# Transformer layer with differential attention and shared plus routed experts

A Trainium2 kernel in raw Bass, and a series of changes to it. Each change is traced through the code, then its result is given.

The kernel runs eight batches of 256 tokens through differential attention, a norm, a shared and routed expert MLP, and a second norm. Iteration `i` does the attention of batch `i`, prepares batch `i + 1`, runs the MLP of batch `i - 1` and finishes batch `i - 2`; the last two batches finish in a tail after the loop. Queries and keys are split into three bf16 parts, go through DRAM in `scratch`, and come back as stacks whose partitions hold six part pairings. Eight PSUM tensors of 512 fp32 columns (`ring`, `ybank`, `misc`, `ff`) take the matmul results, and `xz` holds three batches of residual rows. Every engine has its own instruction stream, and counted semaphores order all accesses between engines and between dependent vector instructions.

## The inputs

The reference program's inputs, by name, type and shape:

~~~text
L0_attn_x: float32 [8, 256, 256]
L0_attn_Wq1: float32 [256, 256]
L0_attn_Wq2: float32 [256, 256]
L0_attn_Wk: float32 [256, 256]
L0_attn_Wv: float32 [256, 256]
L0_attn_Wlam: float32 [256, 16]
L0_attn_Wo: float32 [256, 256]
L0_ffn_router_weight: float32 [8, 256]
L0_ffn_sh_gate: float32 [1024, 256]
L0_ffn_sh_up: float32 [1024, 256]
L0_ffn_sh_down: float32 [256, 1024]
L0_ffn_r_gate: float32 [128, 256]
L0_ffn_r_up: float32 [128, 256]
L0_ffn_r_down: float32 [256, 128]
~~~

## The kernel

This version passes the check below. Parts that the changes do not touch are left out, as marked.

~~~python
from contextlib import ExitStack
import concourse.bass as bass
from concourse import mybir
P = 128
B, T, D = 8, 256, 256
HEADS = 16
HEAD_DIM = D // HEADS
QHEADS = 2 * HEADS
INTER, MOE_INTER, ROUTED = 1024, 128, 8
TT = T // P
DK = D // P
FF_UNITS = (INTER + MOE_INTER) // P
SHARED_UNITS = INTER // P
QK_BLOCKS = 3 * D // P
Q_BLOCKS = 2 * D // P
QK_JOBS = QK_BLOCKS // 2
Q_JOBS = Q_BLOCKS // 2
BLOCK_HEADS = P // HEAD_DIM
PROJ_COLS = 4 * D + HEADS
Q_PARTS = (0, 0, 0, 1, 1, 2)
K_PARTS = (0, 1, 2, 0, 1, 0)
SLOTS = len(Q_PARTS)
K_RUNS = ((5, 1), (3, 2), (0, 3))
STACK_LOADS = SLOTS + len(K_RUNS)
STACK_ROWS = SLOTS * HEAD_DIM
MAX_PARTS = 2
GROUPS = 8
CONSTS = 6
ROUTER_STEPS = 5
NEWTON = 3
LN_STEPS = 2 * TT + 3 + (TT + 1) * NEWTON
NORM1_STEPS = LN_STEPS + 1
V_COLS = 32
RING = 3
STACKS = 2
X_SLOTS = 3
REST_SLOTS = 2
HALF = P // 2
Q_TILES = T // HALF
KEY_BLOCKS = D // P
S_TILE_HEADS = (8, 4, 2, 2)
S_JOBS = tuple((i, j) for i, heads in enumerate(S_TILE_HEADS) for j in range(HEADS // heads))
S_UNITS = len(S_JOBS)
T_UNITS = 3 * GROUPS
DOWN_CHUNKS = 4
QK_AT = (3, 6, 10)
X1T_AT, ROUTER_AT, LOGIT_AT = 11, 15, 19
SHARED_AT, ROUTED_AT = (1, 5, 8, 12), 18
FF_FIRST, FF_MAX, FF_Y0, FF_Y1 = 0, range(1, 4), 7, 8
FF_SCORES = {1: 4, 3: 5, 5: 6}
PROJ_CHUNKS = QK_JOBS + 1
W_PROJ = PROJ_CHUNKS
W_OUT = W_PROJ + 1
W_ROUTER = W_OUT + 1
SCALE = float(HEAD_DIM) ** -0.5
NEG = -3.0e38
EPS = 1e-5
RSQRT_SEED = float(0x5F3759DF - 0x400000)
# ... lines 59 to 62 left out
ALU = mybir.AluOpType
ACT = mybir.ActivationFunctionType
AX_X = mybir.AxisListType.X
def build_layer(nc, x, xT, w_proj, w_out, w_gu, w_down, w_router, out):
    with ExitStack() as ctx:
        def sb(name, shape, dt=F32):
            return ctx.enter_context(nc.sbuf_tensor(name, shape, dt))
        def sem(name):
            return ctx.enter_context(nc.semaphore(name))
        scratch = nc.dram_tensor("qk_parts_dram", [3, HEAD_DIM, BLOCK_HEADS, QK_JOBS, 2 * T], BF16, kind="Internal").ap()
# ... lines 73 to 115 left out
        gu_cols = 2 * FF_UNITS * P
        yv_cols = GROUPS * T
        GU_PIECES = ((1, slice(0, gu_cols), prob_flat[:, DK * PROJ_COLS:DK * PROJ_COLS + gu_cols]),
                     (0, slice(0, yv_cols), yv[:, :, :].rearrange("p g t -> p (g t)")),
                     (0, slice(yv_cols, gu_cols), mlp_out[:, RING, 0:gu_cols - yv_cols]))
        DOWN_PIECES = ((slice(0, RING), mlp_out[:, 0:RING, :]), (slice(RING, 2 * RING), gate_t[:, :, :]),
                       (slice(2 * RING, FF_UNITS), h_full[:, :, :]))
        W_GATE_UP = len(GU_PIECES)
        W_DOWN = W_GATE_UP + len(DOWN_PIECES)
        def proj_chunk(c):
            return slice(c * 2 * P, (c + 1) * 2 * P if c < QK_JOBS else PROJ_COLS)
        ring = [ctx.enter_context(nc.psum_tensor(f"ring{k}", [P, 512], F32)) for k in range(RING)]
        ybank = [ctx.enter_context(nc.psum_tensor(f"ybank{k}", [P, 512], F32)) for k in range(2)]
        misc = ctx.enter_context(nc.psum_tensor("misc", [P, 512], F32))
        ff = [ctx.enter_context(nc.psum_tensor(f"ff{k}", [P, 512], F32)) for k in range(2)]
        xt_loaded, x_loaded = sem("xt_loaded"), sem("x_loaded")
        wp_loaded = [sem(f"wp{c}_loaded") for c in range(PROJ_CHUNKS)]
        wo_loaded, wr_loaded = sem("wo_loaded"), sem("wr_loaded")
        wg_loaded = [sem(f"wg{n}_loaded") for n in range(len(GU_PIECES))]
        wd_loaded = [sem(f"wd{n}_loaded") for n in range(len(DOWN_PIECES))]
        parts_stored = [sem(f"parts{p}_stored") for p in range(3)]
        stack_loaded, max_loaded, out_stored = sem("stack_loaded"), sem("max_loaded"), sem("out_stored")
        consts_made, const_step = sem("consts_made"), sem("const_step")
        w_hi_done, w_lo_done = sem("w_hi_done"), sem("w_lo_done")
        mlp_w_hi_done, mlp_w_lo_done = sem("mlp_w_hi_done"), sem("mlp_w_lo_done")
        xt_hi_done, xt_lo_done = sem("xt_hi_done"), sem("xt_lo_done")
        qk_full, qk_raw_done, qk_h_done, qk_rest_done, qk_m_done, qk_l_done = (sem(n) for n in ("qk_full", "qk_raw_done", "qk_h_done", "qk_rest_done", "qk_m_done", "qk_l_done"))
        v_full, v_copied, v_done = sem("v_full"), sem("v_copied"), sem("v_done")
        s_full, max_done = sem("s_full"), sem("max_done")
        maxT_full, max_h_done, max_l_done = sem("maxT_full"), sem("max_h_done"), sem("max_l_done")
        t_full, exp_done, causal_done, pv_full, yv_done = (sem(n) for n in ("t_full", "exp_done", "causal_done", "pv_full", "yv_done"))
        y1_full, y2_full, y1_done, y2_done, y_done = (sem(n) for n in ("y1_full", "y2_full", "y1_done", "y2_done", "y_done"))
        yT_full, yT_hi_done, yT_lo_done, wo_full, z1_done = (sem(n) for n in ("yT_full", "yT_hi_done", "yT_lo_done", "wo_full", "z1_done"))
        x1_done, x1T_full, x1T_hi_done, x1T_lo_done = (sem(n) for n in ("x1_done", "x1T_full", "x1T_hi_done", "x1T_lo_done"))
        attn_step = sem("attn_step")
        gu_full, gate_th_done, gate_done, h_done, h_hi_done, h_lo_done = (sem(n) for n in ("gu_full", "gate_th_done", "gate_done", "h_done", "h_hi_done", "h_lo_done"))
        logitT_full, logitT_done, logit_full, top_done, top_exp_done = (sem(n) for n in ("logitT_full", "logitT_done", "logit_full", "top_done", "top_exp_done"))
        shared_full, routed_full, z2_shared_done, z2_done, out_done = (sem(n) for n in ("shared_full", "routed_full", "z2_shared_done", "z2_done", "out_done"))
        shared_copied, routed_copied = sem("shared_copied"), sem("routed_copied")
        router_step, norm2_step = sem("router_step"), sem("norm2_step")
        ATTN_STEPS = 1 + 3 * TT + NORM1_STEPS
        def is_first(b):
            return b == 0
        def rest_slot(b, n):
            return rest[:, (b * QK_JOBS + n) % REST_SLOTS, :]
        def s_job(u):
            i, j = S_JOBS[u]
            heads = S_TILE_HEADS[i]
            return i, range(j * heads, (j + 1) * heads), (i + 1) * HALF
        def spot(column):
            return divmod(column, Q_JOBS)
        def psum_order(ap):
            return ap.rearrange("p (h i t) -> p h i t", h=2, i=Q_TILES)
        def part_order(p, n):
            view = "p (i h t) -> p h i t" if n < Q_JOBS else "p (h i t) -> p h i t"
            return parts[:, p, n, :].rearrange(view, h=2, i=Q_TILES)
        def qk_bank(b, n):
            return (ybank[0], ybank[1], misc if is_first(b) else ybank[0])[n]
        block = ctx.enter_context(nc.Block())
        @block.sync
        def _(sp):
            def load_xt(b):
                if not is_first(b):
                    sp.wait_ge(xt_hi_done, b)
                    sp.wait_ge(xt_lo_done, b)
                sp.dma_start(xt_raw[:, :, :], xT[b].rearrange("(k p) t -> p k t", p=P)).then_inc(xt_loaded, 16)
            def store_part(b, n, p):
                sp.wait_ge((qk_h_done, qk_m_done, qk_l_done)[p], b * QK_JOBS + n + 1)
                sp.dma_start(scratch[p].rearrange("d r n t -> r d n t")[:, :, n, :], parts[:, p, n, :]).then_inc(parts_stored[p], 16)
            def store_parts(b, jobs):
                for n in jobs:
                    for p in range(3):
                        store_part(b, n, p)
            def load_stacks(b):
                if b >= STACKS:
                    sp.wait_ge(t_full, (b - STACKS + 1) * T_UNITS)
                for p in range(3):
                    sp.wait_ge(parts_stored[p], (b + 1) * (16 * QK_JOBS))
                    for s in range(SLOTS):
                        if Q_PARTS[s] == p:
                            sp.dma_start(q_stacks[b % STACKS][HEAD_DIM * s:HEAD_DIM * (s + 1), :, :, :], scratch[p, :, :, 0:Q_JOBS, :]).then_inc(stack_loaded, 16)
                    s, count = K_RUNS[p]
                    sp.dma_start(k_stacks[b % STACKS][HEAD_DIM * s:HEAD_DIM * (s + count), :, :, :],
                                 scratch[0:count, :, :, Q_JOBS, :].rearrange("p d r t -> (p d) r t")).then_inc(stack_loaded, 16)
            def load_max(b):
                for p, made in enumerate((max_h_done, max_l_done)):
                    sp.wait_ge(made, b + 1)
                    sp.dma_start(q_stacks[b % STACKS][STACK_ROWS + p:STACK_ROWS + p + 1, :, :, :], max_parts[:, p, :]).then_inc(max_loaded, 16)
            def load_x(b):
                if b >= X_SLOTS:
                    sp.wait_ge(out_stored, (b - X_SLOTS + 1) * 16)
                elif b > 0:
                    sp.wait_ge(w_lo_done, W_ROUTER)
                sp.dma_start(xz[b % X_SLOTS][:, :, :], x[b].rearrange("(t p) d -> p t d", p=P)).then_inc(x_loaded, 16)
            def store_out(b):
                sp.wait_ge(out_done, (b + 1) * TT)
                sp.dma_start(out[b].rearrange("(t p) d -> p t d", p=P), xz[b % X_SLOTS][:, :, :]).then_inc(out_stored, 16)
            def iteration(i, has_next=True, has_last=True):
                load_x(i)
                if has_next:
                    store_parts(i + 1, range(QK_JOBS))
                if i + 2 < B:
                    load_xt(i + 2)
                load_max(i)
                if has_next:
                    load_stacks(i + 1)
                if is_first(i):
                    for n, (units, raw) in enumerate(DOWN_PIECES):
                        sp.dma_start(raw, w_down.rearrange("(n p) d -> p n d", p=P)[:, units, :]).then_inc(wd_loaded[n], 16)
                if has_last:
                    store_out(i - 2)
            load_xt(0)
            for c in range(PROJ_CHUNKS):
                cols = proj_chunk(c)
                sp.dma_start(wp_raw[:, :, cols], w_proj[:, cols].rearrange("(k p) n -> p k n", p=P)).then_inc(wp_loaded[c], 16)
            sp.dma_start(wo_raw, w_out.rearrange("(k p) n -> p k n", p=P)).then_inc(wo_loaded, 16)
            sp.wait_ge(consts_made, 1)
            sp.dma_start(wr_raw[:, :, 0:ROUTED], w_router.rearrange("(k p) n -> p k n", p=P)).then_inc(wr_loaded, 16)
            for n, (k, cols, raw) in enumerate(GU_PIECES):
                sp.dma_start(raw, w_gu[k * P:(k + 1) * P, cols]).then_inc(wg_loaded[n], 16)
            for n, p in ((0, 0), (1, 0), (0, 1), (2, 0), (1, 1), (2, 1), (0, 2), (1, 2), (2, 2)):
                store_part(0, n, p)
            load_xt(1)
            load_stacks(0)
            for i in range(B):
                iteration(i, has_next=i + 1 < B, has_last=i >= 2)
            store_out(B - 2)
            store_out(B - 1)
            sp.wait_ge(out_stored, 16 * B)
        @block.gpsimd
        def _(pool):
            pool.memset(xz[2][:, :, :], 0.0).then_inc(consts_made, 1)
            pool.wait_ge(consts_made, 1)
            for k_stack in k_stacks:
                pool.memset(k_stack[STACK_ROWS:STACK_ROWS + MAX_PARTS, :, :, :], 1.0).then_inc(const_step, 1)
            pool.wait_ge(const_step, STACKS)
            pool.memset(ident[:, :], 0.0).then_inc(const_step, 1)
            pool.memset(ident_b[:, :], 0.0).then_inc(const_step, 1)
            pool.memset(mask_b[:, :], 0.0).then_inc(const_step, 1)
            pool.memset(v_ones[:, :, :, HEAD_DIM:V_COLS], 0.0).then_inc(const_step, 1)
            pool.wait_ge(const_step, STACKS + 4)
            for m in (ident, ident_b):
                pool.affine_select(out=m[:, :], in_=m[:, :], compare_op=ALU.not_equal, fill=1.0, base=0,
                                   pattern=[[-1, P]], channel_multiplier=1).then_inc(consts_made, 1)
# ... lines 260 to 264 left out
            pool.wait_ge(consts_made, CONSTS - 1)
            pool.memset(v_ones[:, :, :, HEAD_DIM:HEAD_DIM + 1], 1.0).then_inc(consts_made, 1)
            def split_xt(b):
                pool.wait_ge(xt_hi_done, b + 1)
                pool.tensor_tensor(xt_lo[:, :, :], xt_raw[:, :, :], xt_hi[:, :, :].bitcast(F32), ALU.subtract).then_inc(xt_lo_done, 1)
            def rest_part(b, n):
                pool.wait_ge(qk_raw_done, (b - 1) * QK_JOBS + n + 1)
                pool.wait_ge(qk_h_done, b * QK_JOBS + n + 1)
                raw = psum_order(rest_slot(b, n))
                pool.tensor_tensor(raw, raw, part_order(0, n), ALU.subtract).then_inc(qk_rest_done, 1)
            def third_part(b, n):
                if not is_first(b):
                    pool.wait_ge(parts_stored[2], b * (16 * QK_JOBS))
                pool.wait_ge(qk_m_done, b * QK_JOBS + n + 1)
                pool.tensor_tensor(part_order(2, n), psum_order(rest_slot(b, n)), part_order(1, n), ALU.subtract).then_inc(qk_l_done, 1)
            def split_weight(n, lo, raw, hi):
                pool.wait_ge(mlp_w_hi_done, n)
                pool.tensor_tensor(lo, raw, hi.bitcast(F32), ALU.subtract).then_inc(mlp_w_lo_done, 1)
            def h_rests(b, units):
                for n in units:
                    pool.wait_ge(h_hi_done, b * FF_UNITS + n + 1)
                    pool.tensor_tensor(h_lo[:, n, :], h_full[:, n % RING, :], h_hi[:, n, :].bitcast(F32),
                                       ALU.subtract).then_inc(h_lo_done, 1)
            def causal(b, groups):
                for g in groups:
                    first = prob[:, g % RING, 0:2, 0:T].rearrange("p x (i c) -> p x i c", i=2)
                    last = prob[:, g % RING, 2, :].rearrange("p (x i c) -> p x i c", x=2, i=2)
                    for units, v in ((2, first), (3, last)):
                        pool.wait_ge(exp_done, b * T_UNITS + 3 * g + units)
                        pool.affine_select(out=v, in_=v, compare_op=ALU.is_ge, fill=0.0, base=0,
                                           pattern=[[0, 2], [HALF, 2], [0, 2], [1, HALF]], channel_multiplier=-1).then_inc(causal_done, 1)
            def add_shared(b):
                z = xz[b % X_SLOTS]
                pool.wait_ge(shared_copied, b + 1)
                pool.tensor_tensor(z[:, :, :], z[:, :, :], shared_out, ALU.add).then_inc(z2_shared_done, 1)
            def add_routed(b):
                z = xz[b % X_SLOTS]
                pool.wait_ge(routed_copied, (b + 1) * TT)
                pool.wait_ge(z2_shared_done, b + 1)
                pool.tensor_tensor(z[:, :, :], z[:, :, :], routed_out, ALU.add).then_inc(z2_done, TT)
            def iteration(i, has_next, has_prev, has_last):
                if has_next:
                    split_xt(i + 1)
                    for n in range(QK_JOBS):
                        rest_part(i + 1, n)
                        third_part(i + 1, n)
                if has_last:
                    add_shared(i - 2)
                    add_routed(i - 2)
                if has_prev:
                    h_rests(i - 1, range(FF_MAX[-1]))
                causal(i, range(0, 1))
                if has_prev:
                    h_rests(i - 1, FF_MAX[-1:])
                for g in range(1, GROUPS):
                    causal(i, range(g, g + 1))
                    if has_prev and g - 1 in FF_SCORES:
                        n = FF_SCORES[g - 1]
                        h_rests(i - 1, range(n, n + 1))
                if has_prev:
                    h_rests(i - 1, range(FF_Y0, FF_UNITS))
                if is_first(i):
                    for n, (units, raw) in enumerate(DOWN_PIECES):
                        split_weight(W_GATE_UP + n + 1, wd_lo[:, units, :], raw, wd_hi[:, units, :])
# ... lines 329 to 334 left out
        def _(act):
            def copy(o, i):
                return nc.scalar.activation(o, i, ACT.Copy)
# ... lines 338 to 354 left out
            def values(b, t):
                act.wait_ge(v_full, b * TT + t + 1)
                copy(v_ones[:, t, :, 0:HEAD_DIM], ring[1 + t][:, 0:D].rearrange("p (h d) -> p h d", h=HEADS)).then_inc(v_copied, 1)
                act.activation(lam_th[:, t, :], ring[1 + t][:, D:D + HEADS], ACT.Tanh, scale=0.5).then_inc(v_done, 1)
            def max_first(b):
                act.wait_ge(maxT_full, b + 1)
# ... lines 361 to 363 left out
            def exps(b, g, units=range(3)):
                for u in units:
                    act.wait_ge(t_full, b * T_UNITS + 3 * g + u + 1)
                    if u == 0 and g >= RING:
                        act.wait_ge(pv_full, b * GROUPS + g - RING + 1)
                    act.activation(prob[:, g % RING, u, :], ring[u][:, :], ACT.Exp, scale=SCALE).then_inc(exp_done, 1)
            def gate_tanh(b, n):
                act.wait_ge(gu_full, b * FF_UNITS + n + 1)
                if is_first(b) and n == 0:
                    act.wait_ge(mlp_w_lo_done, W_DOWN)
                if n >= RING:
                    act.wait_ge(h_done, b * FF_UNITS + n - RING + 1)
                act.activation(gate_t[:, n % RING, :], ff[n % 2][:, 0:T], ACT.Tanh, scale=0.5).then_inc(gate_th_done, 1)
            def h_first(b, n):
                act.wait_ge(h_done, b * FF_UNITS + n + 1)
                copy(h_hi[:, n, :], h_full[:, n % RING, :]).then_inc(h_hi_done, 1)
            def mlp_units(b, units):
# ... lines 381 to 387 left out
            def first_norm(b):
                act.wait_ge(attn_step, (b + 1) * ATTN_STEPS)
                z = xz[b % X_SLOTS]
                for t in range(TT):
                    act.activation(z[:, t, :], z[:, t, :], ACT.Identity, bias=ln_shift[:, t:t + 1],
                                   scale=ln_t[:, 0, 1, t:t + 1]).then_inc(x1_done, 1)
            def x1T_first(b):
                act.wait_ge(x1T_full, b + 1)
# ... lines 396 to 415 left out
            def iteration(i, has_next, has_prev, has_last):
                if has_next:
                    split_xt(i + 1)
                    raw_part(i + 1, 0)
                    first_part(i + 1, 0)
                    second_part(i + 1, 0)
                    raw_part(i + 1, 1)
                    first_part(i + 1, 1)
                if has_prev:
                    first_norm(i - 1)
                if has_next:
                    second_part(i + 1, 1)
                    raw_part(i + 1, 2)
                    first_part(i + 1, 2)
                if has_prev:
                    x1T_first(i - 1)
                if has_next:
                    second_part(i + 1, 2)
                if has_last:
                    copy_shared(i - 2)
                if has_prev:
                    router(i - 1)
                if has_last:
                    scale_routed(i - 2)
                if has_prev:
                    router_exp(i - 1)
                    mlp_units(i - 1, (FF_FIRST,))
                max_first(i)
                if has_prev:
                    mlp_units(i - 1, FF_MAX)
                if is_first(i):
                    act.wait_ge(mlp_w_lo_done, 1)
                exps(i, 0)
                if has_prev:
                    h_first(i - 1, FF_MAX[-1])
                for g in range(1, GROUPS):
                    exps(i, g)
                    if has_prev and g in FF_SCORES:
                        gate_tanh(i - 1, FF_SCORES[g])
                    if has_prev and g - 1 in FF_SCORES:
                        h_first(i - 1, FF_SCORES[g - 1])
                if is_first(i):
                    for n, (units, raw) in enumerate(DOWN_PIECES):
                        split_weight(wd_hi[:, units, :], raw, wd_loaded[n], mlp_w_hi_done)
                if has_prev:
                    gate_tanh(i - 1, FF_Y0)
                    gate_tanh(i - 1, FF_Y1)
                    h_first(i - 1, FF_Y0)
                if has_next:
                    values(i + 1, 0)
                yT_first(i)
                if has_prev:
                    h_first(i - 1, FF_Y1)
                if has_next:
                    values(i + 1, 1)
# ... lines 471 to 500 left out
        def _(pe):
# ... lines 502 to 634 left out
            def x1T_job(b):
# ... lines 636 to 640 left out
                mm.then_inc(x1T_full, 1)
            def gu_units(b, units, router_first=True):
                for n in units:
                    if n == 0:
                        pe.wait_ge(x1T_hi_done, b + 1)
                        pe.wait_ge(x1T_lo_done, b + 1)
                        if router_first:
                            if not is_first(b):
                                pe.wait_ge(routed_copied, b * TT)
                            pe.wait_ge(logitT_done, b + 1)
                    if n == 1:
                        if router_first:
                            pe.wait_ge(top_done, (b + 1) * TT)
                        else:
                            pe.wait_ge(z2_shared_done, b)
                    if n > 1:
                        pe.wait_ge(h_done, b * FF_UNITS + n - 1)
                    if is_first(b) and n == 0:
                        pe.wait_ge(mlp_w_lo_done, W_GATE_UP)
                    for j in range(2):
                        f = slice((2 * n + j) * P, (2 * n + j + 1) * P)
                        for k in range(DK):
                            mm = product(ff[n % 2][:, j * T:(j + 1) * T], wg_hi[:, k, f], wg_lo[:, k, f], x1T_hi[:, k, :], x1T_lo[:, k, :],
                                         k == 0, k == DK - 1)
                    mm.then_inc(gu_full, 1)
            def router_job(b, bank=ff[0]):
                pe.wait_ge(x1T_hi_done, b + 1)
                pe.wait_ge(x1T_lo_done, b + 1)
                if not is_first(b):
                    pe.wait_ge(h_done, b * FF_UNITS)
                else:
                    pe.wait_ge(w_hi_done, W_ROUTER)
# ... lines 673 to 676 left out
            def logit_job(b, bank=ff[1]):
                if not is_first(b) and bank is ff[1]:
                    pe.wait_ge(shared_copied, b)
                pe.wait_ge(logitT_done, b + 1)
                for t in range(TT):
                    mm = pe.transpose(bank[:, t * ROUTED:(t + 1) * ROUTED], logitT[:, t * P:(t + 1) * P], ident[0:ROUTED, 0:ROUTED])
                mm.then_inc(logit_full, 1)
            def down(bank, t, units, first, last):
                for n in units:
                    q = slice(t * P, (t + 1) * P)
                    mm = product(bank[:, t * D:(t + 1) * D], h_hi[:, n, q], h_lo[:, n, q], wd_hi[:, n, :], wd_lo[:, n, :],
                                 n == first, n == last)
                return mm
            def shared_chunk(b, c, bank=ff[1]):
                half = SHARED_UNITS * TT // DOWN_CHUNKS
                t, n = divmod(c * half, SHARED_UNITS)
                if t == 0:
                    pe.wait_ge(h_lo_done, b * FF_UNITS + n + half)
                mm = down(bank, t, range(n, n + half), 0, SHARED_UNITS - 1)
                if c == DOWN_CHUNKS - 1:
                    mm.then_inc(shared_full, 1)
            def routed_job(b, bank=ff[0]):
                if bank is ff[0]:
                    pe.wait_ge(logitT_done, b + 2)
                pe.wait_ge(h_lo_done, (b + 1) * FF_UNITS)
                for t in range(TT):
                    mm = down(bank, t, range(SHARED_UNITS, FF_UNITS), SHARED_UNITS, FF_UNITS - 1)
                mm.then_inc(routed_full, 1)
            def iteration(i, has_next, has_prev, has_last):
                if i == 2:
                    pe.wait_ge(mlp_w_lo_done, W_DOWN)
                pe.wait_ge(stack_loaded, (i + 1) * (16 * STACK_LOADS))
                for u in range(S_UNITS):
                    s_unit(i, u)
                    if has_next and u in QK_AT:
                        qk_job(i + 1, QK_AT.index(u))
                    if has_last and u in SHARED_AT:
                        shared_chunk(i - 2, SHARED_AT.index(u))
                    if has_prev and u == X1T_AT:
                        x1T_job(i - 1)
                    if has_prev and u == ROUTER_AT:
                        router_job(i - 1)
                    if has_last and u == ROUTED_AT:
                        routed_job(i - 2)
                    if has_prev and u == LOGIT_AT:
                        logit_job(i - 1)
                if has_prev:
                    gu_units(i - 1, (FF_FIRST,))
                max_job(i, has_prev)
                if has_prev:
                    gu_units(i - 1, FF_MAX)
                pe.wait_ge(max_loaded, (i + 1) * (16 * MAX_PARTS))
                for g in range(GROUPS + 2):
                    if g < GROUPS:
                        t_group(i, g)
                    if g in FF_SCORES and has_prev:
                        gu_units(i - 1, (FF_SCORES[g],))
                    if g >= 2:
                        pv_group(i, g - 2, has_next)
                y_jobs(i, 0)
                if has_prev:
                    gu_units(i - 1, (FF_Y0,))
                y_jobs(i, 1)
                if has_prev:
                    gu_units(i - 1, (FF_Y1,))
                if has_next:
                    v_job(i + 1, 0)
                yT_job(i)
                if has_next:
                    v_job(i + 1, 1)
                wo_job(i)
# ... lines 748 to 750 left out
            pe.wait_ge(w_lo_done, W_PROJ)
            for t in range(TT):
                v_job(0, t)
            pe.wait_ge(consts_made, CONSTS)
            for i in range(B):
                iteration(i, i + 1 < B, i >= 1, i >= 2)
            for c in range(DOWN_CHUNKS - 1):
                shared_chunk(B - 2, c)
            routed_job(B - 2, ring[1])
            x1T_job(B - 1)
            shared_chunk(B - 2, DOWN_CHUNKS - 1)
            router_job(B - 1, ybank[1])
            gu_units(B - 1, range(0, 1), router_first=False)
            logit_job(B - 1, ybank[0])
            gu_units(B - 1, range(1, FF_UNITS), router_first=False)
            for c in range(DOWN_CHUNKS):
                shared_chunk(B - 1, c, ring[0])
            routed_job(B - 1, ring[2])
        @block.vector
        def _(dve):
            def stepper(semaphore, done):
                count = [done]
                def step(ins):
                    count[0] = count[0] + 1
                    ins.then_inc(semaphore, 1)
                def settle():
                    dve.wait_ge(semaphore, count[0])
                return step, settle
            def norm_stats(which, z, step, settle):
                for t in range(TT):
                    step(dve.bn_stats(ln_stats[:, which, t, :], z[:, t, :]))
            def norm_mean(which, step, settle):
                settle()
# ... lines 784 to 788 left out
            def norm_seed(which, step, settle):
# ... lines 790 to 793 left out
                step(dve.tensor_scalar(ln_t[:, which, 1, :].bitcast(I32), seed, -1.0, RSQRT_SEED, ALU.mult, ALU.add))
            def norm_newton(which, step, settle):
                half_var, r, a = ln_t[:, which, 0, :], ln_t[:, which, 1, :], ln_t[:, which, 2, :]
                settle()
                for t in range(TT):
                    step(dve.scalar_tensor_tensor(a[:, t:t + 1], r[:, t:t + 1], r[:, t:t + 1], half_var[:, t:t + 1], ALU.mult, ALU.mult))
                settle()
                step(dve.scalar_tensor_tensor(r, a, 1.5, r, ALU.subtract, ALU.mult, reverse0=True))
# ... lines 802 to 813 left out
            def split_xt(b):
                dve.wait_ge(xt_hi_done, b + 1)
                dve.tensor_tensor(xt_lo[:, :, :], xt_raw[:, :, :], xt_hi[:, :, :].bitcast(F32), ALU.subtract).then_inc(xt_lo_done, 1)
            def qk_rest(b, n):
                dve.wait_ge(qk_h_done, b * QK_JOBS + n + 1)
                if n >= REST_SLOTS:
                    dve.wait_ge(qk_l_done, n + 1 - REST_SLOTS)
                dve.tensor_tensor(psum_order(rest_slot(b, n)), psum_order(qk_bank(b, n)[:, :]), part_order(0, n), ALU.subtract).then_inc(qk_rest_done, 1)
            def row_max(b, u):
                dve.wait_ge(s_full, b * S_UNITS + u + 1)
                i, columns, keys = s_job(u)
                dve.tensor_reduce(neg_max[:, columns.start:columns.stop, i], ring[u % RING][:, 0:len(columns) * keys].rearrange("p (h k) -> p h k", k=keys),
                                  AX_X, ALU.max,
                                  negate=True).then_inc(max_done, 1)
            def max_second(b):
                dve.wait_ge(max_h_done, b + 1)
                dve.tensor_tensor(max_parts[:, 1, :], misc[0:HEADS * Q_TILES, 0:P], max_parts[:, 0, :], ALU.subtract).then_inc(max_l_done, 1)
            def mlp_unit(b, n):
                dve.wait_ge(gate_th_done, b * FF_UNITS + n + 1)
                dve.scalar_tensor_tensor(gate_t[:, n % RING, :], gate_t[:, n % RING, :], 1.0, ff[n % 2][:, 0:T], ALU.add,
                                         ALU.mult).then_inc(gate_done, 1)
                dve.wait_ge(gate_done, b * FF_UNITS + n + 1)
                if n >= RING:
                    dve.wait_ge(h_lo_done, b * FF_UNITS + n - RING + 1)
                dve.scalar_tensor_tensor(h_full[:, n % RING, :], gate_t[:, n % RING, :], 0.5, ff[n % 2][:, T:2 * T], ALU.mult,
                                         ALU.mult).then_inc(h_done, 1)
            def evacuate_pv(b, g):
                dve.wait_ge(pv_full, b * GROUPS + g + 1)
                dve.tensor_copy(yv[:, g, :], ybank[g % 2][:, 0:T]).then_inc(yv_done, 1)
            def normalize_y(b, t, step, settle):
                def heads(bank):
                    return bank[:, :].rearrange("p (h c) -> p h c", c=V_COLS)
                def wide(r):
                    return r.unsqueeze(2).to_broadcast([P, HEADS, HEAD_DIM])
# ... lines 848 to 854 left out
                dve.tensor_tensor(y1[:, t, :].rearrange(view, h=HEADS), heads(ybank[0])[:, :, 0:HEAD_DIM], wide(recip[:, 0, :]),
                                  ALU.mult).then_inc(y1_done, 1)
                settle()
                dve.wait_ge(y_done, b * TT + t)
                dve.tensor_tensor(y2[:, :].rearrange(view, h=HEADS), heads(ybank[1])[:, :, 0:HEAD_DIM], wide(recip[:, 2, :]),
                                  ALU.mult).then_inc(y2_done, 1)
                dve.wait_ge(y1_done, b * TT + t + 1)
                dve.wait_ge(y2_done, b * TT + t + 1)
                dve.tensor_tensor(y1[:, t, :], y1[:, t, :], y2[:, :], ALU.subtract).then_inc(y_done, 1)
            def yT_second(b):
                dve.wait_ge(yT_hi_done, b + 1)
                dve.tensor_tensor(yT_lo[:, :, :], misc[:, :].rearrange("p (k t) -> p k t", k=DK), yT_hi[:, :, :].bitcast(F32),
                                  ALU.subtract).then_inc(yT_lo_done, 1)
            def add_input(b):
                dve.wait_ge(wo_full, b + 1)
                dve.wait_ge(x_loaded, (b + 1) * 16)
                z = xz[b % X_SLOTS]
                dve.tensor_tensor(z[:, :, :], ybank[0][:, :].rearrange("p (t d) -> p t d", t=TT), z[:, :, :], ALU.add).then_inc(z1_done, 1)
                dve.wait_ge(z1_done, b + 1)
            def x1T_second(b):
                dve.wait_ge(x1T_hi_done, b + 1)
                dve.tensor_tensor(x1T_lo[:, :, :], misc[:, :].rearrange("p (k t) -> p k t", k=DK), x1T_hi[:, :, :].bitcast(F32),
                                  ALU.subtract).then_inc(x1T_lo_done, 1)
            def router_top(b, step, bank=ff[1]):
                dve.wait_ge(logit_full, b + 1)
# ... lines 880 to 883 left out
            def router_sum(b, step, settle):
# ... lines 885 to 891 left out
                step(dve.tensor_tensor(comb[:, 5, :], comb[:, 3, :], comb[:, 4, :], ALU.add))
            def add_shared(b, bank=ff[1]):
                z = xz[b % X_SLOTS]
                dve.wait_ge(shared_full, b + 1)
                dve.tensor_tensor(z[:, :, :], bank[:, :].rearrange("p (t d) -> p t d", t=TT), z[:, :, :], ALU.add).then_inc(z2_shared_done, 1)
            def add_routed(b, bank=ff[0]):
                z = xz[b % X_SLOTS]
                dve.wait_ge(routed_full, b + 1)
                dve.wait_ge(z2_shared_done, b + 1)
                dve.wait_ge(router_step, (b + 1) * ROUTER_STEPS)
                for t in range(TT):
                    dve.scalar_tensor_tensor(z[:, t, :], bank[:, t * D:(t + 1) * D], comb[:, 5, t:t + 1], z[:, t, :], ALU.mult,
                                             ALU.add).then_inc(z2_done, 1)
            def second_norm_start(b, step, settle):
                dve.wait_ge(z2_done, (b + 1) * TT)
                norm_stats(1, xz[b % X_SLOTS], step, settle)
                norm_mean(1, step, settle)
                norm_half(1, step, settle)
                norm_seed(1, step, settle)
            def second_norm_end(b, step, settle):
                settle()
                z = xz[b % X_SLOTS]
                for t in range(TT):
                    dve.tensor_scalar(z[:, t, :], z[:, t, :], ln_mv[:, 1, t, 0:1], ln_t[:, 1, 1, t:t + 1], ALU.subtract,
                                      ALU.mult).then_inc(out_done, 1)
            def iteration(i, has_prev, has_last):
                attn = stepper(attn_step, i * ATTN_STEPS)
                router_steps = stepper(router_step, (i - 1) * ROUTER_STEPS)
                norm2 = stepper(norm2_step, (i - 2) * LN_STEPS)
                if has_prev:
                    before = stepper(attn_step, i * ATTN_STEPS - NORM1_STEPS + TT)
                for u in range(S_UNITS):
                    row_max(i, u)
                    if has_prev:
                        if u < NEWTON + 4:
                            first_norm_step(u, *before)
                        if u - 2 == X1T_AT:
                            x1T_second(i - 1)
                        if u - 1 == LOGIT_AT:
                            router_top(i - 1, router_steps[0])
                if has_prev:
                    mlp_unit(i - 1, FF_FIRST)
                max_second(i)
                attn[0](dve.tensor_scalar(lam[:, :, :], lam_th[:, :, :], 0.5, 0.5, ALU.mult, ALU.add))
                if has_prev:
                    for n in FF_MAX:
                        mlp_unit(i - 1, n)
                        if n == FF_MAX[0]:
                            router_sum(i - 1, *router_steps)
                for g in range(GROUPS):
                    if g == 0 and is_first(i):
                        dve.wait_ge(mlp_w_lo_done, W_GATE_UP)
                    if has_prev and g + 1 in FF_SCORES:
                        mlp_unit(i - 1, FF_SCORES[g + 1])
                    evacuate_pv(i, g)
                    if has_last:
                        if g == 0:
                            second_norm_start(i - 2, *norm2)
                        elif g <= NEWTON:
                            norm_newton(1, *norm2)
                        elif g == NEWTON + 1:
                            second_norm_end(i - 2, *norm2)
                normalize_y(i, 0, *attn)
                if has_prev:
                    mlp_unit(i - 1, FF_Y0)
                normalize_y(i, 1, *attn)
                if has_prev:
                    mlp_unit(i - 1, FF_Y1)
                yT_second(i)
                add_input(i)
                norm_stats(0, xz[i % X_SLOTS], *attn)
            def split_weight(n, lo, raw, hi):
                dve.wait_ge(w_hi_done, n)
                dve.tensor_tensor(lo, raw, hi.bitcast(F32), ALU.subtract).then_inc(w_lo_done, 1)
            def split_mlp_weight(n, lo, raw, hi):
                dve.wait_ge(mlp_w_hi_done, n)
                dve.tensor_tensor(lo, raw, hi.bitcast(F32), ALU.subtract).then_inc(mlp_w_lo_done, 1)
            split_xt(0)
            for c in range(QK_JOBS):
# ... lines 971 to 985 left out
            add_shared(B - 2)
            add_routed(B - 2, ring[1])
            last_router = stepper(router_step, (B - 1) * ROUTER_STEPS)
            router_top(B - 1, last_router[0], ybank[0])
            norm2 = stepper(norm2_step, (B - 2) * LN_STEPS)
            for n in range(FF_UNITS):
                mlp_unit(B - 1, n)
                if n == 0:
                    router_sum(B - 1, *last_router)
                if n == 1:
                    second_norm_start(B - 2, *norm2)
                if 1 < n < NEWTON + 2:
                    norm_newton(1, *norm2)
                if n == NEWTON + 2:
                    second_norm_end(B - 2, *norm2)
            add_shared(B - 1, ring[0])
            add_routed(B - 1, ring[2])
            norm2 = stepper(norm2_step, (B - 1) * LN_STEPS)
            second_norm_start(B - 1, *norm2)
            for _ in range(NEWTON):
                norm_newton(1, *norm2)
            second_norm_end(B - 1, *norm2)
_OUT = ((B, T, D), "float32")
def kernel(**inputs):
    import numpy as np
    import concourse.bacc as bacc
    from concourse.bass_utils import run_bass_kernel_spmd
    a = {n[len("L0_"):]: np.asarray(v) for n, v in inputs.items()}
    gate = np.concatenate([a["ffn_sh_gate"], a["ffn_r_gate"]]).reshape(FF_UNITS, 1, P, D)
    up = np.concatenate([a["ffn_sh_up"], a["ffn_r_up"]]).reshape(FF_UNITS, 1, P, D)
    q_cols = np.concatenate([a["attn_Wq1"], a["attn_Wq2"]], axis=1).reshape(D, Q_JOBS, BLOCK_HEADS, 2, HEAD_DIM)
    q_cols = q_cols.transpose(0, 1, 3, 2, 4).reshape(D, 2 * D)
    arrays = {
        "x": a["attn_x"],
        "xT": a["attn_x"].transpose(0, 2, 1),
        "w_proj": np.concatenate([q_cols, a["attn_Wk"], a["attn_Wv"], a["attn_Wlam"]], axis=1),
        "w_out": a["attn_Wo"],
        "w_gu": np.concatenate([gate, up], axis=1).reshape(2 * FF_UNITS * P, D).T,
        "w_down": np.concatenate([a["ffn_sh_down"], a["ffn_r_down"]], axis=1).T,
        "w_router": a["ffn_router_weight"].T,
    }
    arrays = {n: np.ascontiguousarray(v) for n, v in arrays.items()}
    nc = bacc.Bacc("TRN2", target_bir_lowering=False, num_devices=1, dynamic_dma_scratch_size=1024)
    args = {n: nc.dram_tensor(n, v.shape, mybir.dt.from_np(v.dtype), kind="ExternalInput").ap() for n, v in arrays.items()}
    out = nc.dram_tensor("out", _OUT[0], F32, kind="ExternalOutput").ap()
    build_layer(nc, out=out, **args)
    return run_bass_kernel_spmd(nc, [arrays], core_ids=[0]).results[0]["out"]
~~~

## The check

Each version is built for the chip and then run in the instruction-level simulator with its race detector on. The run must end, and the outputs must be finite and agree with the reference within bounds. A version can fail by a data race (a PSUM bank conflict among them), a semaphore race, a deadlock, NaN or inf, wrong values, a read of memory that it has not written, or a refusal by the build. The simulator fills memory that was never written with NaN and refuses most reads of bytes that still belong to an earlier tile.

## Change 1, to the kernel above

~~~diff
--- before.py
+++ after.py
@@ -128,6 +128,7 @@
         ybank = [ctx.enter_context(nc.psum_tensor(f"ybank{k}", [P, 512], F32)) for k in range(2)]
         misc = ctx.enter_context(nc.psum_tensor("misc", [P, 512], F32))
         ff = [ctx.enter_context(nc.psum_tensor(f"ff{k}", [P, 512], F32)) for k in range(2)]
+        last_shared, last_routed = (ring[0], ring[1]), (ring[2], ybank[1])
         xt_loaded, x_loaded = sem("xt_loaded"), sem("x_loaded")
         wp_loaded = [sem(f"wp{c}_loaded") for c in range(PROJ_CHUNKS)]
         wo_loaded, wr_loaded = sem("wo_loaded"), sem("wr_loaded")
@@ -152,6 +153,7 @@
         logitT_full, logitT_done, logit_full, top_done, top_exp_done = (sem(n) for n in ("logitT_full", "logitT_done", "logit_full", "top_done", "top_exp_done"))
         shared_full, routed_full, z2_shared_done, z2_done, out_done = (sem(n) for n in ("shared_full", "routed_full", "z2_shared_done", "z2_done", "out_done"))
         shared_copied, routed_copied = sem("shared_copied"), sem("routed_copied")
+        last_shared_full, last_routed_full, last_shared_added, last_norm_step = (sem(n) for n in ("last_shared_full", "last_routed_full", "last_shared_added", "last_norm_step"))
         router_step, norm2_step = sem("router_step"), sem("norm2_step")
         ATTN_STEPS = 1 + 3 * TT + NORM1_STEPS
         def is_first(b):
@@ -240,8 +242,10 @@
             for i in range(B):
                 iteration(i, has_next=i + 1 < B, has_last=i >= 2)
             store_out(B - 2)
-            store_out(B - 1)
-            sp.wait_ge(out_stored, 16 * B)
+            for t in range(TT):
+                sp.wait_ge(out_done, (B - 1) * TT + t + 1)
+                sp.dma_start(out[B - 1, t * P:(t + 1) * P, :], xz[(B - 1) % X_SLOTS][:, t, :]).then_inc(out_stored, 16)
+            sp.wait_ge(out_stored, 16 * (B - 1 + TT))
         @block.gpsimd
         def _(pool):
             pool.memset(xz[2][:, :, :], 0.0).then_inc(consts_made, 1)
@@ -763,9 +767,13 @@
             gu_units(B - 1, range(0, 1), router_first=False)
             logit_job(B - 1, ybank[0])
             gu_units(B - 1, range(1, FF_UNITS), router_first=False)
-            for c in range(DOWN_CHUNKS):
-                shared_chunk(B - 1, c, ring[0])
-            routed_job(B - 1, ring[2])
+            for t in range(TT):
+                pe.wait_ge(h_lo_done, (B - 1) * FF_UNITS + SHARED_UNITS // 2)
+                down(last_shared[t], t, range(SHARED_UNITS // 2), 0, SHARED_UNITS - 1)
+                pe.wait_ge(h_lo_done, (B - 1) * FF_UNITS + SHARED_UNITS)
+                down(last_shared[t], t, range(SHARED_UNITS // 2, SHARED_UNITS), 0, SHARED_UNITS - 1).then_inc(last_shared_full, 1)
+                pe.wait_ge(h_lo_done, B * FF_UNITS)
+                down(last_routed[t], t, range(SHARED_UNITS, FF_UNITS), SHARED_UNITS, FF_UNITS - 1).then_inc(last_routed_full, 1)
         @block.vector
         def _(dve):
             def stepper(semaphore, done):
@@ -914,6 +922,33 @@
                 for t in range(TT):
                     dve.tensor_scalar(z[:, t, :], z[:, t, :], ln_mv[:, 1, t, 0:1], ln_t[:, 1, 1, t:t + 1], ALU.subtract,
                                       ALU.mult).then_inc(out_done, 1)
+            def last_tile(t, step, settle):
+                z = xz[(B - 1) % X_SLOTS][:, t, :]
+                one = slice(t, t + 1)
+                half_var, r, a = ln_t[:, 1, 0, one], ln_t[:, 1, 1, one], ln_t[:, 1, 2, one]
+                dve.wait_ge(last_shared_full, t + 1)
+                dve.tensor_tensor(z, last_shared[t][:, t * D:(t + 1) * D], z, ALU.add).then_inc(last_shared_added, 1)
+                dve.wait_ge(last_routed_full, t + 1)
+                dve.wait_ge(last_shared_added, t + 1)
+                dve.wait_ge(router_step, B * ROUTER_STEPS)
+                step(dve.scalar_tensor_tensor(z, last_routed[t][:, t * D:(t + 1) * D], comb[:, 5, one], z, ALU.mult, ALU.add))
+                settle()
+                step(dve.bn_stats(ln_stats[:, 1, t, :], z))
+                settle()
+                step(dve.bn_aggr(ln_mv[:, 1, t, :], ln_stats[:, 1, t, :]))
+                settle()
+                step(dve.tensor_scalar(half_var, ln_mv[:, 1, t, 1:2], EPS, 0.5, ALU.add, ALU.mult))
+                settle()
+                step(dve.tensor_scalar(ln_i[:, 1, one], half_var.bitcast(I32), 1, None, ALU.logical_shift_right))
+                settle()
+                step(dve.tensor_scalar(r.bitcast(I32), ln_i[:, 1, one], -1.0, RSQRT_SEED, ALU.mult, ALU.add))
+                for _ in range(NEWTON):
+                    settle()
+                    step(dve.scalar_tensor_tensor(a, r, r, half_var, ALU.mult, ALU.mult))
+                    settle()
+                    step(dve.scalar_tensor_tensor(r, a, 1.5, r, ALU.subtract, ALU.mult, reverse0=True))
+                settle()
+                dve.tensor_scalar(z, z, ln_mv[:, 1, t, 0:1], r, ALU.subtract, ALU.mult).then_inc(out_done, 1)
             def iteration(i, has_prev, has_last):
                 attn = stepper(attn_step, i * ATTN_STEPS)
                 router_steps = stepper(router_step, (i - 1) * ROUTER_STEPS)
@@ -998,13 +1033,9 @@
                     norm_newton(1, *norm2)
                 if n == NEWTON + 2:
                     second_norm_end(B - 2, *norm2)
-            add_shared(B - 1, ring[0])
-            add_routed(B - 1, ring[2])
-            norm2 = stepper(norm2_step, (B - 1) * LN_STEPS)
-            second_norm_start(B - 1, *norm2)
-            for _ in range(NEWTON):
-                norm_newton(1, *norm2)
-            second_norm_end(B - 1, *norm2)
+            last_step, last_settle = stepper(last_norm_step, 0)
+            for t in range(TT):
+                last_tile(t, last_step, last_settle)
 _OUT = ((B, T, D), "float32")
 def kernel(**inputs):
     import numpy as np
~~~

The change splits the last batch's down projection, residual additions, second norm and output store by token tile, giving each tile its own PSUM banks and new semaphores. Two things are to be checked: whether the earlier readers of `ring[1]` and `ybank[1]` have finished before `down` writes those banks, and whether the waits in `last_tile` order each write of `z`, `ln_mv` and `ln_t` before its later reads.

In the tail `routed_job(B - 2, ring[1])` fills `ring[1]`, and the vector engine's `add_routed(B - 2, ring[1])` reads it and brings `z2_done` to 14. `second_norm_start(B - 2, *norm2)` waits for 14 at `n == 1`, before `mlp_unit(B - 1, 2)` is issued. The first `down` waits for `h_lo_done` at 63 + 4 = 67, which follows `h_done` through `h_first` and `h_rests`, so that read is over. `ybank[1]` holds the product of `router_job`; `logit_job` waits for `logitT_done` at 8, the count `gu_units` uses before reusing `router_job`'s default bank. Both banks are free.

In `last_tile` the add into `z` raises `last_shared_added`, awaited at `t + 1` before the routed add. From there each `step` raises `last_norm_step`, and `settle()` waits for all issued so far: one routed add, five steps up to the seed, six Newton steps. The closing `tensor_scalar` therefore waits for 12, then 24. Every read of `z`, `ln_mv` and `ln_t` follows its write. `out_done` at 15 and 16 releases the two stores, and nine stores give 144.

Verdict: it passes the check.

Result: the version passed the check.

## Change 2, on top of change 1

~~~diff
--- before.py
+++ after.py
@@ -768,10 +768,8 @@
             logit_job(B - 1, ybank[0])
             gu_units(B - 1, range(1, FF_UNITS), router_first=False)
             for t in range(TT):
-                pe.wait_ge(h_lo_done, (B - 1) * FF_UNITS + SHARED_UNITS // 2)
-                down(last_shared[t], t, range(SHARED_UNITS // 2), 0, SHARED_UNITS - 1)
                 pe.wait_ge(h_lo_done, (B - 1) * FF_UNITS + SHARED_UNITS)
-                down(last_shared[t], t, range(SHARED_UNITS // 2, SHARED_UNITS), 0, SHARED_UNITS - 1).then_inc(last_shared_full, 1)
+                down(last_shared[t], t, range(SHARED_UNITS), 0, SHARED_UNITS - 1).then_inc(last_shared_full, 1)
                 pe.wait_ge(h_lo_done, B * FF_UNITS)
                 down(last_routed[t], t, range(SHARED_UNITS, FF_UNITS), SHARED_UNITS, FF_UNITS - 1).then_inc(last_routed_full, 1)
         @block.vector
~~~

The change replaces the two half-range `down` calls on `last_shared[t]`, each behind its own `h_lo_done` wait, with one call over all shared units behind the larger count. Two things are to be checked: whether the remaining `h_lo_done` wait covers every `h_hi` and `h_lo` unit that call reads, and whether `last_shared_full` still rises once per tile after one complete accumulation group in `last_shared[t]`.

The new call runs `range(SHARED_UNITS)`, units 0 to 7, and reads `h_hi[:, n, q]` and `h_lo[:, n, q]` of each. It stands behind `h_lo_done` at 63 + 8 = 71. The version it starts from read units 0 to 3 behind 67 and units 4 to 7 behind this same 71, so every read now has a wait at least as large. `h_rests` raises `h_lo_done` only after waiting on `h_hi_done` for the unit, so the count covers the `h_hi` copies too. All nine `gu_units` of the batch are issued before this wait, and `mlp_unit` waits on neither `last_shared_full` nor `last_routed_full`, so 71 can be reached.

`down` passes `n == first` with 0 and `n == last` with 7. One call over 0 to 7 therefore opens the group once and closes it once, as the two halves did together, in the same unit order and columns. It returns its last `mm`, which raises `last_shared_full` by one. The TensorE page of the Trainium skill states that matmuls complete in program order, so counts 1 and 2 mark complete sums in `ring[0]` and `ring[1]`.

Verdict: it passes the check.

Result: the version passed the check.

## Change 3, on top of change 2

~~~diff
--- before.py
+++ after.py
@@ -929,7 +929,7 @@
                 dve.wait_ge(last_routed_full, t + 1)
                 dve.wait_ge(last_shared_added, t + 1)
                 dve.wait_ge(router_step, B * ROUTER_STEPS)
-                step(dve.scalar_tensor_tensor(z, last_routed[t][:, t * D:(t + 1) * D], comb[:, 5, one], z, ALU.mult, ALU.add))
+                step(dve.scalar_tensor_tensor(z, ring[2][:, t * D:(t + 1) * D], comb[:, 5, one], z, ALU.mult, ALU.add))
                 settle()
                 step(dve.bn_stats(ln_stats[:, 1, t, :], z))
                 settle()
~~~

The change makes `last_tile` take the routed product from `ring[2]` for every token tile, where it used to take it from `last_routed[t]`. Two things are to be checked: whether columns `t * D:(t + 1) * D` of `ring[2]` hold tile `t`'s routed sum for each `t`, and whether `last_routed_full` orders the matmuls that write those columns before the read.

`last_routed` is `(ring[2], ybank[1])`, and the tensor engine calls `down(last_routed[t], t, ...)`, which writes columns `t * D:(t + 1) * D` of that bank. Tile 0's routed sum lands in columns 0 to 255 of `ring[2]`; tile 1's lands in columns 256 to 511 of `ybank[1]`. The changed read takes columns 256 to 511 of `ring[2]` for `t` = 1. `exps` reads all 512 columns of that bank at `u` = 2, so that half was filled with attention logits. Tile 0's group leaves them alone: the PSUM page of the Trainium skill states that the first matmul of a group clears status bits, not data.

`last_routed_full` reaches 2 after tile 1's matmuls into `ybank[1]`. The wait for 2 holds, but it orders writes to a bank that is no longer read.

For `t` = 0 the address is right. For `t` = 1 leftover logits, scaled by `comb[:, 5, one]`, are added to `z` in place of the expert output. The norm then runs on that sum, and tokens 128 to 255 of batch 7 are stored wrong.

Verdict: it gives wrong values.

Result: the version gave wrong values.

~~~text
output 0 (8, 256, 256): relative error 3.450e-01 (under 2e-2 is asked for); farthest at (7, 159, 177): -3.7735724449157715 for 2.3057501316070557
~~~

## Change 4, on top of change 1

~~~diff
--- before.py
+++ after.py
@@ -20,8 +20,7 @@
 Q_PARTS = (0, 0, 0, 1, 1, 2)
 K_PARTS = (0, 1, 2, 0, 1, 0)
 SLOTS = len(Q_PARTS)
-K_RUNS = ((5, 1), (3, 2), (0, 3))
-STACK_LOADS = SLOTS + len(K_RUNS)
+STACK_LOADS = 2 * SLOTS
 STACK_ROWS = SLOTS * HEAD_DIM
 MAX_PARTS = 2
 GROUPS = 8
@@ -194,11 +193,11 @@
                 for p in range(3):
                     sp.wait_ge(parts_stored[p], (b + 1) * (16 * QK_JOBS))
                     for s in range(SLOTS):
+                        rows = slice(s, STACK_ROWS, SLOTS)
                         if Q_PARTS[s] == p:
-                            sp.dma_start(q_stacks[b % STACKS][HEAD_DIM * s:HEAD_DIM * (s + 1), :, :, :], scratch[p, :, :, 0:Q_JOBS, :]).then_inc(stack_loaded, 16)
-                    s, count = K_RUNS[p]
-                    sp.dma_start(k_stacks[b % STACKS][HEAD_DIM * s:HEAD_DIM * (s + count), :, :, :],
-                                 scratch[0:count, :, :, Q_JOBS, :].rearrange("p d r t -> (p d) r t")).then_inc(stack_loaded, 16)
+                            sp.dma_start(q_stacks[b % STACKS][rows, :, :, :], scratch[p, :, :, 0:Q_JOBS, :]).then_inc(stack_loaded, 16)
+                        if K_PARTS[s] == p:
+                            sp.dma_start(k_stacks[b % STACKS][rows, :, :, :].rearrange("p r h t -> p r (h t)"), scratch[p, :, :, Q_JOBS, :]).then_inc(stack_loaded, 16)
             def load_max(b):
                 for p, made in enumerate((max_h_done, max_l_done)):
                     sp.wait_ge(made, b + 1)
~~~

The change loads each slot of `q_stacks` and `k_stacks` into partitions `SLOTS` apart instead of a contiguous block, with one DMA per K slot. Two things are to be checked: whether the `rows` slices fill all `STACK_ROWS` partitions with the same part and dimension pairing in both stacks, and whether `STACK_LOADS` equals the DMAs that raise `stack_loaded` per batch.

`slice(s, STACK_ROWS, SLOTS)` is `slice(s, 96, 6)`: partitions s, s + 6, up to s + 90, sixteen of them. The six slots are disjoint and cover 0 to 95; rows 96 and 97, with the maxima and the ones, stay untouched. Row 6d + s receives dimension d of part `Q_PARTS[s]` in `q_stacks` and of part `K_PARTS[s]` in `k_stacks`. The old `K_RUNS` gave slots 0 to 5 the key parts 0, 1, 2, 0, 1, 0, which is `K_PARTS`. Both members of each pair move to the same new partition, and a matmul sums over partitions, so a contraction over rows 0 to 95 adds the same products. The stride of six sits in dim 0 of the DMA destination, the dim that the DMA page of the Trainium skill says selects partitions. Each load reads `scratch[p]` behind `parts_stored[p]`.

Each slot matches one `p` in `Q_PARTS` and one in `K_PARTS`, so a batch issues six Q and six K DMAs. `STACK_LOADS` is 12, and the tensor engine waits for 192 per batch. `qk_job(i + 1)` comes after that wait, so the next batch's loads cannot supply the count.

Verdict: it passes the check.

Result: the version passed the check.
